# A change to a kernel

A Trainium2 kernel in raw Bass. Each change is traced through the code before it is run; then its result is given, and at the end why.

## The inputs

From the reference program:

~~~python
kernel_name = 'mk_flamingo_gated_d2_seqx_r4_b286a4'
~~~

The reference program's inputs, by name, type and shape:

~~~text
x: float32 [4, 1024, 256]
ctx_1024: float32 [4, 77, 256]
mask_BxS_ff1: float32 [4, 1024]
mask_BxS2_ik0: int32 [4, 77]
g_xattn: float32 [2]
g_ffn: float32 [2]
L0_xattn_Ws: float32 [256, 256]
L0_xattn_W: float32 [256, 256]
L0_xattn_w: float32 [256, 1]
L0_xattn_b: float32 [1, 256]
L0_xattn_Wcw: float32 [1, 256]
L0_xattn_bcw: float32 [1]
L0_xattn_Wcb: float32 [1, 256]
L0_xattn_bcb: float32 [1]
L0_ffn_W: float32 [256, 256]
L0_ffn_b: float32 [256]
L0_ffn_lora_down: float32 [4, 100]
L0_ffn_lora_up: float32 [50, 4]
L0_ffn_down_aux: float32 [100, 256]
L0_ffn_up_aux: float32 [256, 50]
L1_xattn_Wq: float32 [256, 256]
L1_xattn_bq: float32 [256]
L1_xattn_Wk: float32 [256, 256]
L1_xattn_bk: float32 [256]
L1_xattn_Wv: float32 [256, 256]
L1_xattn_bv: float32 [256]
L1_xattn_Wo: float32 [256, 256]
L1_xattn_bo: float32 [256]
L1_ffn_router_w: float32 [16, 256]
L1_ffn_bias: float32 [16]
L1_ffn_gate_w: float32 [16, 256, 256]
L1_ffn_up_w: float32 [16, 256, 256]
L1_ffn_down_w: float32 [16, 256, 256]
L1_ffn_sh_gate_w: float32 [256, 512]
L1_ffn_sh_up_w: float32 [256, 512]
L1_ffn_sh_down_w: float32 [512, 256]
~~~

## The kernel

This version passes the check below. Parts that the changes do not touch are left out, as marked.

~~~python
from contextlib import ExitStack
import numpy as np
import concourse.bass as bass
from concourse import mybir
F32 = mybir.dt.float32
F16 = mybir.dt.float16
I32 = mybir.dt.int32
ALU = mybir.AluOpType
ACT = mybir.ActivationFunctionType
AX = mybir.AxisListType.X
P = 128
D = 256
KC = D // P
B, S, TXT = 4, 1024, 77
TOK = 512
NT = TOK // P
STEPS = B * S // TOK
HALVES = S // TOK
HEADS, DH = 16, 16
# ... lines 20 to 25 left out
SL = 4 * GRP
E, NG, EPG, TOPG, TOPK = 16, 4, 4, 2, 4
EX = E + 2
NEG = -1e30
# ... lines 30 to 47 left out
class Step:
    def __init__(self, const, r=None):
        self.const, self.r, self.half = const, r, const % HALVES
# ... lines 51 to 56 left out
    def index(self):
        return self.const if self.r is None else self.r * 2 + self.const
# ... lines 59 to 73 left out
    def link(self, ins):
        ins.then_inc(self.sem, 1)
        self.n += 1
        self.eng.wait_ge(self.sem, self.at(self.per or 0, self.n))
def build(nc, a, out):
    ctx = ExitStack()
    with ctx:
        ctx.enter_context(nc.allow_non_contiguous_dma(reason="small vectors and matrices, once"))
        def sb(name, shape, dt=F32):
            return ctx.enter_context(nc.sbuf_tensor(name, shape, dt))
        def sem(name):
            return ctx.enter_context(nc.semaphore(name))
# ... lines 86 to 89 left out
        W0h, W0l, W1h, W1l, Wqh, Wql, Wkh, Wkl, Wvh, Wvl, Woh, Wol = (
            sb(n, [P, KC, D], F16) for n in ("W0h", "W0l", "W1h", "W1l", "Wqh", "Wql",
                                             "Wkh", "Wkl", "Wvh", "Wvl", "Woh", "Wol"))
        RWh, RWl = sb("RWh", [P, KC, E], F16), sb("RWl", [P, KC, E], F16)
        ident = sb("ident", [P, P])
# ... lines 95 to 98 left out
        text_bias = sb("text_bias", [P, KC, B * TXT])
# ... lines 100 to 103 left out
        coef_w, coef_b = sb("coef_w", [P, B, SL]), sb("coef_b", [P, B, SL])
        text_mask = sb("text_mask", [P, B, SL])
        ctxT_hi, ctxT_lo = sb("ctxT_hi", [P, KC, B * TXT], F16), sb("ctxT_lo", [P, KC, B * TXT], F16)
        gains = sb("gains", [P, 4])
        bcol = sb("bcol", [P, KC])
        bq, bk = sb("bq", [P, KC]), sb("bk", [P, KC])
        wc_cols = sb("wc_cols", [P, 2, KC])
        bc_row = sb("bc_row", [P, 2])
        b1_row, bo_row, bv_row = sb("b1_row", [P, D]), sb("bo_row", [P, D]), sb("bv_row", [P, D])
# ... lines 113 to 131 left out
        combine = sb("combine", [P, 2, NT, EX])
# ... lines 133 to 138 left out
        Ws = x_flat[:, 0:512].rearrange("p (k d) -> p k d", k=KC)
        ctx_rows = x_flat[:, 512:1536].rearrange("p (b d) -> p b d", b=B)
        ctxT = work[:, 0:KC * B * TXT].rearrange("p (k t) -> p k t", k=KC)
        o0 = KC * B * TXT
        mask_int = work[:, o0:o0 + B * TXT].bitcast(I32).rearrange("p (b t) -> p b t", b=B)
        o0 += B * TXT
        up_rows = work[:, o0:o0 + 100].rearrange("p (c u) -> p c u", c=2)
        lora_dT = work[:, o0 + 100:o0 + 104]
        lora_uT = work[:, o0 + 104:o0 + 154]
        down_aux = work[:, o0 + 154:o0 + 410]
        lora1 = work[:, o0 + 410:o0 + 666]
        lora2 = work[:, o0 + 666:o0 + 922]
        up_auxT = work[:, o0 + 922:o0 + 1178]
        rw_rows = work[:, o0 + 1178:o0 + 1434].rearrange("p (k d) -> p k d", k=KC)
# ... lines 153 to 168 left out
        small_stage = [t[:, h].rearrange("p k t -> p (k t)").bitcast(F32) for t in (eT_hi, eT_lo) for h in range(2)]
        small_stage += [t[:, :, :].rearrange("p k t -> p (k t)").bitcast(F32) for t in (qT_hi, qT_lo)]
        RING = len(stage)
        down_tmp = [(hid_hi, hid_lo, n) for n in range(4)]
        psF = ctx.enter_context(nc.psum_tensor("psF", [P, 3, 512], F32))
        psG = ctx.enter_context(nc.psum_tensor("psG", [P, 2, 512], F32))
        psU = ctx.enter_context(nc.psum_tensor("psU", [P, 2, 512], F32))
        psY = ctx.enter_context(nc.psum_tensor("psY", [P, 2, D], F32))
        RHO = 2
        consts = sem("consts")
# ... lines 179 to 181 left out
        text_loaded, wc_loaded, lora_loaded, rows_loaded = (
            sem(n) for n in ("text_loaded", "wc_loaded", "lora_loaded", "rows_loaded"))
        small_loaded = [sem(f"small_loaded{n}") for n in range(6)]
# ... lines 185 to 187 left out
        setup_pe, setup_dve, setup_act, setup_chain, pool_chain = (
            sem(n) for n in ("setup_pe", "setup_dve", "setup_act", "setup_chain", "pool_chain"))
# ... lines 190 to 192 left out
        feat_ready = sem("feat_ready")
# ... lines 194 to 271 left out
        def _(sp):
            def load_x(st):
                if st.const:
                    sp.wait_ge(xn_ready, st.at(3, -2))
                sp.dma_start(xin[:, :, :], xv[st.index()]).then_inc(x_loaded, 16)
            def load_scan(st):
                if st.const:
                    sp.wait_ge(xn_scan, st.at(1, 0))
                sp.dma_start(xscan[:, :, :], xv[st.index()]).then_inc(xscan_loaded, 16)
            load_scan(Step(0))
            sp.dma_start(ctx_rows[0:TXT], a["ctx_1024"].rearrange("b t d -> t b d")).then_inc(text_loaded, 16)
            sp.dma_start(Ws, w256(a["L0_xattn_Ws"])).then_inc(text_loaded, 16)
            sp.dma_start(wcol[:, :], a["L0_xattn_w"].rearrange("(k p) o -> p (k o)", p=P)).then_inc(text_loaded, 16)
            sp.dma_start(bcol[:, :], a["L0_xattn_b"].rearrange("o (k p) -> p (k o)", p=P)).then_inc(text_loaded, 16)
            smalls = ["L0_xattn_W", "L0_ffn_W", "L1_xattn_Wk", "L1_xattn_Wv", "L1_xattn_Wq", "L1_xattn_Wo"]
            for n, name in enumerate(smalls):
                dst = small_stage[n].rearrange("p (k d) -> p k d", k=KC)
                sp.dma_start(dst, w256(a[name])).then_inc(small_loaded[n], 16)
            for n, name in enumerate(("Wcw", "Wcb")):
                sp.dma_start(wc_cols[:, n, :], a[f"L0_xattn_{name}"].rearrange("o (k p) -> p (o k)", p=P)).then_inc(wc_loaded, 16)
            for n, name in enumerate(("bcw", "bcb")):
                sp.dma_start(bc_row[:, n:n + 1], a[f"L0_xattn_{name}"].partition_broadcast(P)).then_inc(wc_loaded, 16)
            sp.dma_start(mask_int, a["mask_BxS2_ik0"].partition_broadcast(P)).then_inc(wc_loaded, 16)
            sp.dma_start(up_rows, a["L0_ffn_up_aux"].rearrange("(c p) u -> p c u", p=P)).then_inc(lora_loaded, 16)
            sp.dma_start(lora_dT[0:100], a["L0_ffn_lora_down"].rearrange("r d -> d r")).then_inc(lora_loaded, 16)
            sp.dma_start(lora_uT[0:4], a["L0_ffn_lora_up"].rearrange("u r -> r u")).then_inc(lora_loaded, 16)
            sp.dma_start(down_aux[0:100], a["L0_ffn_down_aux"]).then_inc(lora_loaded, 16)
            sp.dma_start(rw_rows[0:E], a["L1_ffn_router_w"].rearrange("e (k p) -> e k p", k=KC)).then_inc(lora_loaded, 16)
            for n, name in enumerate(("g_xattn", "g_ffn")):
                sp.dma_start(gains[:, 2 * n:2 * n + 2], a[name].partition_broadcast(P)).then_inc(rows_loaded, 16)
            for dst, name in ((bq, "L1_xattn_bq"), (bk, "L1_xattn_bk")):
                sp.dma_start(dst[:, :], a[name].rearrange("(k p) -> p k", p=P)).then_inc(rows_loaded, 16)
            for dst, name in ((b1_row, "L0_ffn_b"), (bo_row, "L1_xattn_bo"), (bv_row, "L1_xattn_bv"), (rbias, "L1_ffn_bias")):
                sp.dma_start(dst[:, :], a[name].partition_broadcast(P)).then_inc(rows_loaded, 16)
            load_scan(Step(1))
            load_x(Step(0))
            for n in range(len(staged) + RING):
                if n >= RING:
                    sp.wait_ge(split_done, n - RING + 1)
                    e, what = staged[n - RING]
                    if what == "down":
                        src = down_tmp[e % 4]
                        sp.dma_start(down_dram[e, :, 0:TOK], src[0][:, e % 4, :]).then_inc(down_stored[e % 4], 16)
                        sp.dma_start(down_dram[e, :, TOK:2 * TOK], src[1][:, e % 4, :]).then_inc(down_stored[e % 4], 16)
# ... lines 316 to 318 left out
            for n in range(4):
                sp.wait_ge(down_stored[n], 32 * len(range(n, EX, 4)))
# ... lines 321 to 327 left out
            def rest(ex, load_next_scan=True, load_middle=True):
# ... lines 329 to 332 left out
                if ex.const:
                    before = Step(ex.const - 1, ex.r)
                    sp.wait_ge(y_used, before.at(HID, HID))
                    sp.dma_start(ov[before.index()], x[:, before.half]).then_inc(stored[before.half], 16)
                for e in range(3, EX):
# ... lines 338 to 351 left out
            for h in range(2):
                sp.wait_ge(stored[h], 16 * B)
        @block.gpsimd
        def _(pool):
            cn = Chain(pool, pool_chain)
            cn.begin(lambda per, k: k)
            cn.link(pool.memset(ident[:, :], 0.0))
            pool.affine_select(out=ident[:, :], in_=ident[:, :], compare_op=ALU.not_equal, fill=1.0,
                               base=0, pattern=[[-1, P]], channel_multiplier=1).then_inc(consts, 1)
            cn.link(pool.memset(wslide[:, :, :], 0.0))
            pool.wait_ge(text_loaded, 64)
            for k in range(KC):
                last = pool.tensor_tensor(wslide[:, k, 31:32], wslide[:, k, 31:32], wcol[:, k:k + 1], ALU.add)
            last.then_inc(consts, 1)
            cn.link(pool.memset(head_mask[:, :, :], 1.0))
            cn.link(pool.affine_select(out=head_mask[:, :, :], in_=head_mask[:, :, :], compare_op=ALU.is_ge, fill=0.0,
                                       base=0, pattern=[[-DH, HC], [0, TXT]], channel_multiplier=1))
            pool.affine_select(out=head_mask[:, :, :], in_=head_mask[:, :, :], compare_op=ALU.is_ge, fill=0.0,
                               base=DH - 1, pattern=[[DH, HC], [0, TXT]], channel_multiplier=-1).then_inc(consts, 1)
            cn.link(pool.memset(pair_mask[:, :, :, :], 1.0))
            cn.link(pool.affine_select(out=pair_mask[:, :, :, :], in_=pair_mask[:, :, :, :], compare_op=ALU.is_ge, fill=0.0,
                                       base=0, pattern=[[P, PCH], [-TXT, HC], [0, DH]], channel_multiplier=1))
            pool.affine_select(out=pair_mask[:, :, :, :], in_=pair_mask[:, :, :, :], compare_op=ALU.is_ge, fill=0.0,
                               base=TXT - 1, pattern=[[-P, PCH], [TXT, HC], [0, DH]], channel_multiplier=-1).then_inc(consts, 1)
            cn.link(pool.memset(head_sel[:, :, :, :], 0.0))
            pool.affine_select(out=head_sel[:, :, :, :], in_=head_sel[:, :, :, :], compare_op=ALU.not_equal, fill=1.0,
                               base=0, pattern=[[-HC, KC], [-1, HC], [0, TXT]], channel_multiplier=1).then_inc(consts, 1)
            cn.link(pool.memset(lower[:, :, :], 1.0))
            pool.affine_select(out=lower[:, :, :], in_=lower[:, :, :], compare_op=ALU.is_ge, fill=0.0,
                               base=-1, pattern=[[1, E], [-1, E]], channel_multiplier=0).then_inc(consts, 1)
            last = pool.tensor_copy(V_hi[:, :, :, P:P + HC], pair_mask[:, :, :, 0].unsqueeze(2).to_broadcast([P, PCH, KC, HC]))
            last.then_inc(consts, 1)
            pool.memset(peak[:, :, :], 0.0).then_inc(consts, 1)
            pool.memset(peakT[:, :], 0.0).then_inc(consts, 1)
            def slot(i, sc, st, ex):
                if ex and i % 3 > 0:
# ... lines 388 to 391 left out
                    pool.tensor_tensor(hid_lo[:, q % 4], tile3[:, q % 3], hid_hi[:, q % 4], ALU.subtract).then_inc(glo_done, 1)
                kst, k0 = kv_stage(i, sc, st)
                if kst and 0 <= k0 < KVN:
                    for n in range(2 * k0, min(2 * (k0 + 1), 9)):
                        pool.wait_ge(kv_hi, kst.batch_at(9, n + 1))
                        lo, hi, src = kv_parts(n)
                        pool.tensor_tensor(lo, src, hi, ALU.subtract).then_inc(kv_lo, 1)
                if st is None:
                    return
                for m in range(2 * PCH):
                    if i == SCORE_SLOTS[m]:
                        k, rows = m % PCH, ROWS[m % PCH]
                        pool.wait_ge(p_hi_ready, st.at(2 * PCH, m + 1))
                        pool.tensor_tensor(p_lo[0:rows, k], p32[0:rows, m % 2], p_hi[0:rows, k], ALU.subtract).then_inc(p_lo_ready, 1)
            run(pool, None, slot)
        @block.tensor
        def _(pe):
            def product(out_, terms):
                for n, (lh, ll, rh, rl) in enumerate(terms):
                    pe.matmul(out_, lh, rh, start=n == 0, stop=False)
                    pe.matmul(out_, lh, rl, start=False, stop=False)
                    last = pe.matmul(out_, ll, rh, start=False, stop=n == len(terms) - 1)
                return last
            def turn(out_, in_, rows=P):
                return pe.transpose(out_, in_, ident[0:rows, 0:rows])
            pe.wait_ge(consts, 1)
            pe.wait_ge(text_loaded, 64)
            for b in range(B):
# ... lines 420 to 456 stand in the diff
                    pe.wait_ge(lo_ready, ex.at(8, 8))
                if ex.const == 0 and f == 0:
                    pe.wait_ge(split_done, 3 * e + 2)
                if q >= 2 or ex.const:
                    pe.wait_ge(g_done, ex.at(HID, q - 1))
                for ps, wh, wl in ((psG, gate_hi, gate_lo), (psU, up_hi, up_lo)):
                    last = product(ps[:, f], [(wh[:, e, k, f * P:(f + 1) * P], wl[:, e, k, f * P:(f + 1) * P],
                                               eT_hi[:, ex.half, k], eT_lo[:, ex.half, k]) for k in range(KC)])
                last.then_inc(gu_ps, 1)
            def down_half(ex, e, hf):
                if hf == 0:
                    pe.wait_ge(glo_done, ex.at(HID, 2 * e + 2))
# ... lines 469 to 471 left out
                for t in (2 * hf, 2 * hf + 1):
                    last = product(psY[:, t % 2], [(hid_hi[:, (2 * e + f) % 4, t * P:(t + 1) * P],
# ... lines 474 to 476 left out
            def transpose_x(done):
                for c in range(KC):
                    for t in range(NT):
                        last = turn(psF[:, c, t * P:(t + 1) * P], xn[:, t, c * P:(c + 1) * P])
                    last.then_inc(done, 1)
            def rho_set(st, g, c):
                js = range(min(4, TXT - 4 * g))
                pe.wait_ge(h_ready, st.at(2 * TXT, 8 * g + (c + 1) * len(js)))
                for j in js:
                    n = 8 * g + c * len(js) + j
                    last = pe.matmul(psF[32 * j:32 * j + 32, RHO, :], wslide[:, c, 31 - g:63 - g], tanh_tiles[:, n % HRING],
                                     start=g == 0 and c == 0, stop=c == 1 and 4 * (g + 1) + j >= TXT)
                last.then_inc(rho_part, 1)
            def prelude(j, st):
                if j == NORM1T:
                    pe.wait_ge(xn_scan, st.at(1, 1))
                    if st.const == 1:
                        pe.wait_ge(kv_hi, 9)
# ... lines 495 to 508 stand in the diff
                        if s == 0:
                            if st.const == 0:
                                pe.wait_ge(consts, 2)
                            else:
                                pe.wait_ge(rhoT_ready, st.at(1, 0))
                        rho_set(st, s // 2, s % 2)
            def slot(i, sc, st, ex):
                if ex:
                    k = i % 3
                    due = halves_at(ex, i)
                    if due:
                        down_half(*due)
                    if k < 2:
                        gate_up(ex, 2 * (i // 3) + k)
                if sc:
# ... lines 524 to 531 stand in the diff
                        pe.wait_ge(ctx8_ready, kst.batch_at(1, 1))
                        if kst.const:
                            pe.wait_ge(sm_sub, kst.at(1, 1))
                        else:
                            pe.wait_ge(feat_ready, 2)
                    flat_hi = ctx8_hi.rearrange("p k h t -> p k (h t)")
                    flat_lo = ctx8_lo.rearrange("p k h t -> p k (h t)")
                    for n in range(2 * k0, min(2 * (k0 + 1), 9)):
                        if n >= 2:
                            pe.wait_ge(kv_hi, kst.batch_at(9, n - 1))
                        if n < 4:
                            c, hf = n // 2, n % 2
                            last = product(psF[:, n % 2, 0:PH], [(Wkh[:, k, c * P:(c + 1) * P], Wkl[:, k, c * P:(c + 1) * P],
                                                                  flat_hi[:, k, hf * PH:(hf + 1) * PH],
                                                                  flat_lo[:, k, hf * PH:(hf + 1) * PH]) for k in range(KC)])
                        else:
                            m = n - 4
                            rows = ROWS[m]
                            last = product(psF[0:rows, n % 2, 0:D], [(flat_hi[:, k, m * P:m * P + rows],
                                                                      flat_lo[:, k, m * P:m * P + rows],
                                                                      Wvh[:, k, :], Wvl[:, k, :]) for k in range(KC)])
# ... lines 553 to 555 left out
                if i == SOFT:
                    pe.wait_ge(rhoT_ready, st.at(1, 1))
                    if st.const < STEPS - 1:
                        pe.wait_ge(feat_ready, st.at(2, 4))
                    else:
                        pe.wait_ge(score_ready, st.at(1, 0))
                    for t in range(NT):
                        last = turn(psF[:, 0, t * P:(t + 1) * P], rhoT[:, t * P:(t + 1) * P])
# ... lines 564 to 571 left out
                if i == LIN:
                    pe.wait_ge(lo_ready, st.at(8, 2))
                    for t in range(NT):
                        last = product(psF[:, t // 2, t % 2 * D:t % 2 * D + D],
                                       [(xT_hi[:, k, t * P:(t + 1) * P], xT_lo[:, k, t * P:(t + 1) * P],
                                         W1h[:, k, :], W1l[:, k, :]) for k in range(KC)])
# ... lines 578 to 582 left out
                if i == QPROJ:
                    pe.wait_ge(lo_ready, st.at(8, 4))
                    for c in range(KC):
                        product(psF[:, c], [(Wqh[:, k, c * P:(c + 1) * P], Wql[:, k, c * P:(c + 1) * P],
                                             xT_hi[:, k], xT_lo[:, k]) for k in range(KC)]).then_inc(q_ps, 1)
                for u in range(8):
                    if i == PEAK_SLOTS[u]:
# ... lines 590 to 596 left out
                        for hf in range(2):
                            last = pe.matmul(psF[:, hf, 0:PH], qT_hi[:, c, t * P:(t + 1) * P],
                                             K_hi[:, c, hf * PH:(hf + 1) * PH], start=True, stop=True)
                        last.then_inc(peak_ps, 1)
                if i == PEAKT:
                    pe.wait_ge(peak_used, st.at(8, 8))
                    for t in range(NT):
                        last = pe.transpose(psF[0:32, 0, t * P:(t + 1) * P], peak[:, t, :], ident[:, :])
                    last.then_inc(peakT_ps, 1)
                for m in range(2 * PCH):
                    if i == SCORE_SLOTS[m]:
# ... lines 608 to 614 left out
                        dst = psF[0:rows, k % 2]
                        cut = slice(k * P, k * P + rows)
                        pe.matmul(dst, K_hi[:, c, cut], qT_hi[:, c], start=True, stop=False)
                        pe.matmul(dst, K_hi[:, c, cut], qT_lo[:, c], start=False, stop=False)
                        pe.matmul(dst, K_lo[:, c, cut], qT_hi[:, c], start=False, stop=False)
                        pe.matmul(dst, head_sel[:, c].rearrange("p h t -> p (h t)")[:, cut], peakT[:, :],
# ... lines 621 to 660 left out
        def _(act):
            def high_half(dst, ready, per, n, st, done):
                for c in range(KC):
                    act.wait_ge(ready, st.at(per, 2 * n + c + 1))
                    act.copy(dst[:, c], psF[:, c]).then_inc(done, 1)
# ... lines 666 to 668 left out
            def scan(i, st):
                for s in range(SETS):
                    if i == tanh_slots(st)[s]:
                        g, c = s // 2, s % 2
                        if s == 0:
                            act.wait_ge(feat_ready, st.at(2, 2))
                            if st.const:
                                act.wait_ge(rho_part, st.at(SETS, 0))
                            if st.const == 0:
                                act.wait_ge(rows_loaded, 128)
                                act.activation(gains[:, :], gains[:, :], ACT.Tanh).then_inc(setup_act, 1)
                        js = range(min(4, TXT - 4 * g))
# ... lines 681 to 686 left out
            def slot(i, sc, st, ex):
                if sc:
                    scan(i, sc)
                if ex:
                    if i % 3 > 0:
# ... lines 692 to 695 left out
                        else:
                            act.wait_ge(down_stored[q], 32 * len(range(q, EX, 4)))
                        act.copy(hid_hi[:, q % 4], tile3[:, q % 3]).then_inc(ghi_done, 1)
                    if i % 3 < 2:
# ... lines 700 to 705 left out
                        act.activation(tile3[:, q % 3], psG[:, q % 2], ACT.Tanh, scale=0.5).then_inc(tanh_done, 1)
                for phase, nx in preludes(i, sc):
# ... lines 708 to 726 left out
                if i == PEAKT:
                    act.wait_ge(peakT_ps, st.at(1, 1))
                    act.mul(peakT[0:32, :], psF[0:32, 0], -1.0).then_inc(peakT_ready, 1)
                for m in range(2 * PCH):
                    if i == SCORE_SLOTS[m]:
# ... lines 732 to 735 left out
                        act.activation(p32[0:rows, m % 2], psF[0:rows, k % 2], ACT.Exp).then_inc(p_ready, 1)
# ... lines 737 to 742 left out
                if i == ROUTE:
                    act.wait_ge(logit_ps, st.at(1, 1))
                    act.activation(rs[:, 0], psF[:, 0, 0:NT * E].rearrange("p (t e) -> p t e", t=NT), ACT.Tanh,
                                   scale=0.5).then_inc(score_ready, 1)
            run(act, prelude, slot)
        @block.vector
        def _(dve):
            su = Chain(dve, setup_chain)
            su.begin(lambda per, k: k)
            fr = Chain(dve, front_chain)
            rc = Chain(dve, route_chain)
            sn = Chain(dve, scan_chain)
            kv = Chain(dve, kv_chain)
            def split(ch, hi, lo, src):
                ch.link(dve.tensor_copy(hi, src))
                return dve.tensor_tensor(lo, src, hi, ALU.subtract)
# ... lines 759 to 807 stand in the diff
                if what == "down":
                    if e >= 4:
                        dve.wait_ge(down_stored[e % 4], 32 * (e // 4))
                    hi, lo, src = hid_hi[:, e % 4], hid_lo[:, e % 4], stage[n % RING]
                else:
                    hi, lo = (gate_hi, gate_lo) if what == "gate" else (up_hi, up_lo)
                    hi, lo, src = hi[:, e], lo[:, e], stage[n % RING].rearrange("p (k d) -> p k d", k=KC)
                split(su, hi, lo, src).then_inc(split_done, 1)
            def moments(ch, src, norm):
                mean = norm[:, 0]
                for t in range(NT):
                    last = dve.bn_stats(stats[:, t, :], src[:, t, :])
                ch.link(last)
                dve.tensor_tensor(mean, stats[:, :, 1], stats[:, :, 4], ALU.add)
                dve.tensor_tensor(dif[:, :], stats[:, :, 1], stats[:, :, 4], ALU.subtract)
                ch.link(dve.tensor_tensor(veps[:, :], stats[:, :, 2], stats[:, :, 5], ALU.add))
                dve.tensor_scalar(mean, mean, 0.5, None, ALU.mult)
                dve.tensor_tensor(dif[:, :], dif[:, :], dif[:, :], ALU.mult)
                ch.link(dve.tensor_scalar(veps[:, :], veps[:, :], 1.0 / D, EPS, ALU.mult, ALU.add))
                ch.link(dve.scalar_tensor_tensor(out=veps[:, :], in0=dif[:, :], scalar=0.25, in1=veps[:, :],
                                                 op0=ALU.mult, op1=ALU.add))
            def inverse_root(ch, rstd):
                ch.link(dve.tensor_scalar(rstd.bitcast(I32), veps[:, :].bitcast(I32), -0.5, 1597463007.0,
                                          ALU.mult, ALU.add))
                for _ in range(3):
                    ch.link(dve.tensor_tensor(nwt[:, :], rstd, rstd, ALU.mult))
                    ch.link(dve.scalar_tensor_tensor(out=nwt[:, :], in0=nwt[:, :], scalar=-0.5, in1=veps[:, :],
                                                     op0=ALU.mult, op1=ALU.mult))
                    ch.link(dve.scalar_tensor_tensor(out=rstd, in0=nwt[:, :], scalar=1.5, in1=rstd,
                                                     op0=ALU.add, op1=ALU.mult))
            def normalise(ch, src, norm, done):
                inverse_root(ch, norm[:, 1])
                for t in range(NT):
                    last = dve.tensor_scalar(xn[:, t, :], src[:, t, :], norm[:, 0, t:t + 1], norm[:, 1, t:t + 1],
                                             ALU.subtract, ALU.mult)
                last.then_inc(done, 1)
            def low_half(hi, lo, ready, per, n, st, done):
                for c in range(KC):
                    dve.wait_ge(ready, st.at(per, 2 * n + c + 1))
                    dve.tensor_tensor(lo[:, c], psF[:, c], hi[:, c], ALU.subtract).then_inc(done, 1)
            def compare(v, n, a_, b_):
                mine = v.unsqueeze(3).to_broadcast([P, NT, n, n])
                theirs = v.unsqueeze(2).to_broadcast([P, NT, n, n])
                low = lower[:, 0:n, 0:n].unsqueeze(1).to_broadcast([P, NT, n, n])
                dve.tensor_tensor(a_, theirs, mine, ALU.is_gt)
                fr.link(dve.tensor_tensor(b_, theirs, mine, ALU.is_equal))
                fr.link(dve.tensor_tensor(b_, b_, low, ALU.mult))
            def count(dst, a_, b_):
                fr.link(dve.tensor_tensor(a_, a_, b_, ALU.add))
                fr.link(dve.tensor_reduce(dst, a_, AX, ALU.add))
            def route(part, st):
                score, biased = rs[:, 1], rs[:, 2]
                by = biased.rearrange("p t (g n) -> p t g n", g=NG)
                if part == 0:
                    dve.wait_ge(score_ready, st.at(1, 1))
                    fr.link(dve.tensor_scalar(score, rs[:, 0], 0.5, 0.5, ALU.mult, ALU.add))
                    fr.link(dve.tensor_tensor(biased, score, rbias[:, :].unsqueeze(1).to_broadcast([P, NT, E]), ALU.add))
                    group_part(by)
                if part == 1:
                    compare(rs[:, 6], E, rank_a, rank_b)
                if part == 2:
                    count(rs[:, 7], rank_a, rank_b)
            def group_part(by):
# ... lines 871 to 881 left out
                fr.link(dve.tensor_tensor(gscore, top, second, ALU.add))
# ... lines 883 to 885 left out
                fr.link(dve.tensor_scalar(chosen, grank, float(TOPG), None, ALU.is_lt))
                fr.link(dve.tensor_scalar(off, chosen, 1.0, None, ALU.subtract))
                masked = rs[:, 6].rearrange("p t (g n) -> p t g n", g=NG)
                fr.link(dve.tensor_tensor(masked, by, chosen.unsqueeze(3).to_broadcast([P, NT, NG, EPG]), ALU.mult))
                fr.link(dve.tensor_tensor(masked, masked, off.unsqueeze(3).to_broadcast([P, NT, NG, EPG]), ALU.add))
            def choose(st):
                rc.begin(st.at)
                score = rs[:, 1]
                rc.link(dve.tensor_scalar(rs[:, 8], rs[:, 7], float(TOPK), None, ALU.is_lt))
                rc.link(dve.tensor_tensor(rs[:, 9], rs[:, 8], score, ALU.mult))
                total, scale = rs[:, 10, :, 0], rs[:, 10, :, 1]
                rc.link(dve.tensor_reduce(total, rs[:, 9], AX, ALU.add))
                rc.link(dve.tensor_scalar(total, total, 1e-20, None, ALU.add))
                rc.link(dve.reciprocal(scale, total))
                rc.link(dve.tensor_scalar(scale, scale, 0.5 * SCALE, gains[:, 3:4], ALU.mult, ALU.mult))
                rc.link(dve.tensor_tensor(combine[:, st.half, :, 0:E], rs[:, 9],
                                          scale.unsqueeze(2).to_broadcast([P, NT, E]), ALU.mult))
                rc.end()
            def add_y(ex, e, hf):
                dve.wait_ge(y_ps, ex.at(HID, 2 * e + hf + 1))
                if e:
                    dve.wait_ge(y_used, ex.at(HID, 2 * (e - 1) + hf + 1))
                for t in (2 * hf, 2 * hf + 1):
                    xt = x[:, ex.half, t]
                    last = dve.scalar_tensor_tensor(out=xt, in0=psY[:, t % 2], scalar=combine[:, ex.half, t, e:e + 1],
                                                    in1=xt, op0=ALU.mult, op1=ALU.add)
                last.then_inc(y_used, 1)
            def prelude(j, st):
                if j == NORM1:
                    sn.begin(st.at)
                    dve.wait_ge(xscan_loaded, st.at(16, 16))
                    moments(sn, xscan, scan_norm[:, st.half])
# ... lines 918 to 926 stand in the diff
                    dve.wait_ge(feat_ps, st.at(1, 1))
                    dve.tensor_copy(feat[:, :, :], psF[:, 0:KC]).then_inc(feat_ready, 1)
                    dve.tensor_copy(text_now[:, :, :], text_bias[:, :, bass.ds(st.batch() * TXT, TXT)]).then_inc(feat_ready, 1)
# ... lines 930 to 937 stand in the diff
                if ex:
                    e, k = i // 3, i % 3
                    due = halves_at(ex, i)
                    if due:
                        add_y(*due)
                    if k < 2:
                        q = 2 * e + k
                        dve.wait_ge(tanh_done, ex.at(HID, q + 1))
                        dve.scalar_tensor_tensor(out=tile3[:, q % 3], in0=tile3[:, q % 3], scalar=1.0, in1=psG[:, k],
# ... lines 947 to 958 stand in the diff
                    prelude(phase, nx)
                kst, k0 = kv_stage(i, sc, st)
                if kst and k0 == -2:
                    kv.begin(kst.batch_at)
                    t0 = kst.batch() * TXT
                    for dst, src in ((ctx8_hi, ctxT_hi), (ctx8_lo, ctxT_lo)):
                        for k2 in range(KC):
                            s = src[:, k2, bass.ds(t0, TXT)].unsqueeze(1).to_broadcast([P, HC, TXT])
                            last = dve.tensor_copy(dst[:, k2], s)
                    last.then_inc(ctx8_ready, 1)
                if kst and 0 <= k0 < KVN:
                    for n in range(2 * k0, min(2 * (k0 + 1), 9)):
                        lo, hi, tmp = kv_parts(n)
# ... lines 972 to 974 left out
                        if n < 4:
                            c, hf = n // 2, n % 2
                            mask = head_mask[:, HC // 2 * hf:HC // 2 * (hf + 1)].rearrange("p h t -> p (h t)")
                            kv.link(dve.scalar_tensor_tensor(out=tmp, in0=psF[:, n % 2, 0:PH], scalar=bk[:, c:c + 1], in1=mask,
                                                             op0=ALU.add, op1=ALU.mult))
                        else:
                            m, rows = n - 4, ROWS[n - 4]
                            kv.link(dve.tensor_tensor(kv32[0:rows, n % 2, 0:D], psF[0:rows, n % 2, 0:D], bv_row[0:rows, :],
                                                      ALU.add))
                            mask = pair_mask[0:rows, m].rearrange("p h d -> p (h d)").unsqueeze(1).to_broadcast([rows, KC, P])
                            kv.link(dve.tensor_tensor(tmp, tmp, mask, ALU.mult))
                        dve.tensor_copy(hi, tmp).then_inc(kv_hi, 1)
# ... lines 987 to 992 left out
                if i == SOFT:
                    dve.wait_ge(rho_ps, st.at(1, 1))
                    rho = psF[:, 0].rearrange("p (t j i) -> p t j i", t=NT, j=4)[:, :, :, 0:GRP]
                    mask = text_mask[:, bass.ds(b, 1), :].rearrange("p b (j i) -> p b j i", j=4).to_broadcast([P, NT, 4, GRP])
                    fr.link(dve.tensor_tensor(sm[:, 0].rearrange("p t (j i) -> p t j i", j=4), rho, mask, ALU.add))
                    fr.link(dve.tensor_reduce(smax[:, :], sm[:, 0], AX, ALU.max))
                    dve.tensor_tensor(sm[:, 1], sm[:, 0], smax[:, :].unsqueeze(2).to_broadcast([P, NT, SL]),
                                      ALU.subtract).then_inc(sm_sub, 1)
                if i == SOFT + 1:
                    dve.wait_ge(sm_exp, st.at(1, 1))
                    dve.tensor_reduce(sden[:, :], sm[:, 2], AX, ALU.add)
                    for n, coef in enumerate((coef_w, coef_b)):
                        cf = coef[:, bass.ds(b, 1), :].to_broadcast([P, NT, SL])
                        fr.link(dve.tensor_tensor(sm[:, n], sm[:, 2], cf, ALU.mult))
                        fr.link(dve.tensor_reduce(snum[:, n], sm[:, n], AX, ALU.add))
                    fr.link(dve.reciprocal(sden[:, :], sden[:, :]))
                    dve.tensor_tensor(film[:, :, :], snum[:, :, :], sden[:, :].unsqueeze(1).to_broadcast([P, 2, NT]),
                                      ALU.mult).then_inc(film_in, 1)
                if i == FILM:
                    dve.wait_ge(film_ready, st.at(1, 1))
                    mean, rstd = scan_norm[:, st.half, 0], scan_norm[:, st.half, 1]
                    fr.link(dve.tensor_scalar(film[:, :, :], film[:, :, :], gains[:, 0:1], None, ALU.mult))
                    fr.link(dve.tensor_tensor(film[:, 0], film[:, 0], rstd, ALU.mult))
                    fr.link(dve.tensor_tensor(nwt[:, :], film[:, 0], mean, ALU.mult))
                    dve.tensor_scalar(film[:, 0], film[:, 0], 1.0, None, ALU.add)
                    fr.link(dve.tensor_tensor(film[:, 1], film[:, 1], nwt[:, :], ALU.subtract))
                if i == X1:
# ... lines 1020 to 1022 left out
                    for t in range(NT):
                        last = dve.tensor_scalar(xs[:, t], xin[:, t], film[:, 0, t:t + 1], film[:, 1, t:t + 1],
                                                 ALU.mult, ALU.add)
# ... lines 1026 to 1031 left out
                if i == LN2T:
                    low_half(xT_hi, xT_lo, hi_ready, 8, 0, st, lo_ready)
                    fr.link(dve.tensor_tensor(xs, xs, b1_row[:, :].unsqueeze(1).to_broadcast([P, NT, D]), ALU.add))
                if i == LIN:
                    for j in range(2):
                        dve.wait_ge(lin_ps, st.at(2, j + 1))
                        xj = xs[:, 2 * j:2 * j + 2].rearrange("p t d -> p (t d)")
                        last = dve.scalar_tensor_tensor(out=xj, in0=psF[:, j], scalar=gains[:, 2:3], in1=xj,
                                                        op0=ALU.mult, op1=ALU.add)
# ... lines 1041 to 1043 left out
                if i == QPROJ:
                    for c in range(KC):
                        dve.wait_ge(q_ps, st.at(2, c + 1))
                        dve.tensor_scalar(xn_t[:, c], psF[:, c], float(DH) ** -0.5, bq[:, c:c + 1], ALU.mult,
                                          ALU.add).then_inc(q32_ready, 1)
                    for c in range(KC):
                        dve.wait_ge(q_hi, st.at(2, c + 1))
                        dve.tensor_tensor(qT_lo[:, c], xn_t[:, c], qT_hi[:, c], ALU.subtract).then_inc(q_lo, 1)
# ... lines 1052 to 1112 left out
~~~

## The check

Each version is built for the chip and then run in the instruction-level simulator with its race detector on. The run must end, and the outputs must be finite and agree with the reference within bounds. A version can fail by a data race, a semaphore race, a deadlock, NaN or inf, wrong values, a read of memory that it has not written, or a refusal by the build. The simulator fills memory that was never written with NaN and refuses most reads of bytes that still belong to an earlier tile. The race detector takes semaphore waits and drains, with what follows from them, as order. Queue order serves between TensorE's matmuls and transposes, except in the row-tile case below; on another engine it does not order a compute instruction's write after an earlier compute instruction's read, whatever the distance. It also counts as data races, when nothing orders them, two engines on one PSUM bank and 32-partition quadrant, reads included; two matmuls from different row tiles of one tiling mode into one bank and quadrant; and two Pool instructions in which different Q7 cores both read or both write the same 16 partitions, the cores being counted from each operand's start partition. A wait on an engine's compute instruction covers its earlier compute instructions. Most reads of SBUF or PSUM bytes last written under another tensor's name are refused, padding included.

## Change 1, to the kernel above

~~~diff
--- before.py
+++ after.py
@@ -420,37 +420,42 @@
                 for k in range(KC):
                     last = turn(psG[:, k, b * TXT:(b + 1) * TXT], ctx_rows[0:TXT, b, k * P:(k + 1) * P], TXT)
             last.then_inc(setup_pe, 1)
-            pe.wait_ge(setup_dve, 1)
-            for c in range(KC):
-                for k in range(KC):
-                    last = pe.matmul(psU[:, c, 0:B * TXT], Ws[:, k, c * P:(c + 1) * P], ctxT[:, k, :],
-                                     start=k == 0, stop=k == KC - 1)
-            last.then_inc(setup_pe, 1)
-            def setup_rest():
-                pe.wait_ge(wc_loaded, 80)
-                for n in range(2):
+            def setup(part):
+                if part == 0:
+                    pe.wait_ge(setup_dve, 2)
+                    for c in range(KC):
+                        for k in range(KC):
+                            last = pe.matmul(psU[:, c, 0:B * TXT], Ws[:, k, c * P:(c + 1) * P], ctxT[:, k, :],
+                                             start=k == 0, stop=k == KC - 1)
+                    last.then_inc(setup_pe, 1)
+                if part == 1:
+                    pe.wait_ge(wc_loaded, 80)
+                    for n in range(2):
+                        for k in range(KC):
+                            last = pe.matmul(psG[:, n, 0:B * TXT], wc_cols[:, n, k:k + 1].to_broadcast([P, P]), ctxT[:, k, :],
+                                             start=k == 0, stop=k == KC - 1)
+                    last.then_inc(setup_pe, 1)
+                if part == 2:
+                    pe.wait_ge(lora_loaded, 80)
+                    pe.wait_ge(feat_ready, 2)
+                    for c in range(2):
+                        pe.transpose(psY[0:50, 0, c * P:(c + 1) * P], up_rows[:, c, :], ident[:, :])
                     for k in range(KC):
-                        last = pe.matmul(psG[:, n, 0:B * TXT], wc_cols[:, n, k:k + 1].to_broadcast([P, P]), ctxT[:, k, :],
-                                         start=k == 0, stop=k == KC - 1)
-                last.then_inc(setup_pe, 1)
-                pe.wait_ge(lora_loaded, 80)
-                pe.wait_ge(feat_ready, 2)
-                for c in range(2):
-                    pe.transpose(psY[0:50, 0, c * P:(c + 1) * P], up_rows[:, c, :], ident[:, :])
-                for k in range(KC):
-                    turn(psY[:, 1, 128 + k * E:128 + (k + 1) * E], rw_rows[0:E, k, :], E)
-                pe.matmul(psF[0:4, 0, 0:D], lora_dT[0:100, :], down_aux[0:100, :], start=True, stop=True).then_inc(setup_pe, 1)
-                pe.wait_ge(setup_dve, 4)
-                pe.matmul(psF[0:50, 0, 0:D], lora_uT[0:4, 0:50], lora1[0:4, :], start=True, stop=True).then_inc(setup_pe, 1)
-                pe.wait_ge(setup_dve, 5)
-                pe.wait_ge(small_loaded[1], 16)
-                wnat = small_stage[1].rearrange("p (o d) -> p o d", o=2)
-                for k in range(KC):
-                    pe.matmul(psU[:, k, 0:D], lora2[0:50, k * P:(k + 1) * P], up_auxT[0:50, :], start=True, stop=False)
-                    for o in range(2):
-                        last = pe.matmul(psU[:, k, o * P:(o + 1) * P], wnat[:, o, k * P:(k + 1) * P], ident[:, :],
-                                         start=False, stop=o == 1)
-                last.then_inc(setup_pe, 1)
+                        turn(psY[:, 1, 128 + k * E:128 + (k + 1) * E], rw_rows[0:E, k, :], E)
+                    pe.matmul(psF[0:4, 0, 0:D], lora_dT[0:100, :], down_aux[0:100, :], start=True, stop=True).then_inc(setup_pe, 1)
+                if part == 3:
+                    pe.wait_ge(setup_dve, 4)
+                    pe.matmul(psF[0:50, 0, 0:D], lora_uT[0:4, 0:50], lora1[0:4, :], start=True, stop=True).then_inc(setup_pe, 1)
+                if part == 4:
+                    pe.wait_ge(setup_dve, 5)
+                    pe.wait_ge(small_loaded[1], 16)
+                    wnat = small_stage[1].rearrange("p (o d) -> p o d", o=2)
+                    for k in range(KC):
+                        pe.matmul(psU[:, k, 0:D], lora2[0:50, k * P:(k + 1) * P], up_auxT[0:50, :], start=True, stop=False)
+                        for o in range(2):
+                            last = pe.matmul(psU[:, k, o * P:(o + 1) * P], wnat[:, o, k * P:(k + 1) * P], ident[:, :],
+                                             start=False, stop=o == 1)
+                    last.then_inc(setup_pe, 1)
             def gate_up(ex, q):
                 e, f = q // 2, q % 2
                 if q == 0:
@@ -495,14 +500,18 @@
                     if st.const >= 2:
                         pe.wait_ge(score_ready, st.at(1, -1))
                     transpose_x(xT_scan)
+                    if st.const == 0:
+                        setup(0)
                 if j == FEAT:
                     if st.const == 0:
-                        pe.wait_ge(setup_dve, 3)
+                        pe.wait_ge(setup_dve, 1)
                     pe.wait_ge(lo_scan, st.at(2, 2))
                     for c in range(KC):
                         last = product(psF[:, c], [(W0h[:, k, c * P:(c + 1) * P], W0l[:, k, c * P:(c + 1) * P],
                                                     xT_hi[:, k], xT_lo[:, k]) for k in range(KC)])
                     last.then_inc(feat_ps, 1)
+                    if st.const == 0:
+                        setup(1)
             def scan(i, st):
                 for s in range(SETS):
                     if i == tanh_slots(st)[s] + 1:
@@ -524,8 +533,8 @@
                     scan(i, sc)
                 for phase, nx in preludes(i, sc):
                     prelude(phase, nx)
-                if sc and sc.const == 0 and i == 3:
-                    setup_rest()
+                if sc and sc.const == 0 and i in (2, 6, 9):
+                    setup((2, 6, 9).index(i) + 2)
                 kst, k0 = kv_stage(i, sc, st)
                 if kst and 0 <= k0 < KVN:
                     if k0 == 0:
@@ -759,49 +768,55 @@
             su.link(dve.memset(coef_w[:, :, :], 0.0))
             su.link(dve.memset(coef_b[:, :, :], 0.0))
             su.link(dve.memset(text_mask[:, :, :], -3e38))
-            def setup_text():
-                dve.wait_ge(setup_pe, 1)
-                su.link(dve.tensor_copy(ctxT, psG[:, :, 0:B * TXT]))
-                split(su, ctxT_hi[:, :, :], ctxT_lo[:, :, :], ctxT).then_inc(setup_dve, 1)
-                dve.wait_ge(setup_pe, 2)
-                dve.wait_ge(text_loaded, 64)
-                for c in range(KC):
-                    last = dve.tensor_scalar(text_bias[:, c, :], psU[:, c, 0:B * TXT], bcol[:, c:c + 1], None, ALU.add)
-                last.then_inc(setup_dve, 1)
-                dve.wait_ge(small_loaded[0], 16)
-                split(su, W0h[:, :, :], W0l[:, :, :], small_stage[0].rearrange("p (k d) -> p k d", k=KC)).then_inc(setup_dve, 1)
-            def setup_rest():
-                def by_slot(dst, src, op):
-                    whole = TXT // 4
-                    d = dst.rearrange("p (j i) -> p i j", j=4)
-                    op(d[:, 0:whole, :], src[:, 0:4 * whole].rearrange("p (i j) -> p i j", j=4))
-                    su.link(op(d[:, whole, 0:TXT - 4 * whole], src[:, 4 * whole:TXT]))
-                dve.wait_ge(setup_pe, 3)
-                dve.wait_ge(wc_loaded, 80)
-                for b in range(B):
-                    for n, dst in enumerate((coef_w, coef_b)):
-                        by_slot(dst[:, b], psG[:, n, b * TXT:(b + 1) * TXT], lambda d, s: dve.tensor_copy(d, s))
-                    by_slot(text_mask[:, b], mask_int[:, b],
-                            lambda d, s: dve.tensor_scalar(d, s, 1.0, -NEG, ALU.subtract, ALU.mult))
-                dve.wait_ge(setup_pe, 4)
-                dve.tensor_copy(up_auxT[0:50, :], psY[0:50, 0, :])
-                split(su, RWh[:, :, :], RWl[:, :, :], psY[:, 1, 128:128 + KC * E].rearrange("p (k e) -> p k e", k=KC))
-                dve.tensor_copy(lora1[0:4, :], psF[0:4, 0, 0:D]).then_inc(setup_dve, 1)
-                dve.wait_ge(setup_pe, 5)
-                dve.tensor_copy(lora2[0:50, :], psF[0:50, 0, 0:D]).then_inc(setup_dve, 1)
-                for n, (hi, lo) in ((2, (Wkh, Wkl)), (3, (Wvh, Wvl)), (4, (Wqh, Wql)), (5, (Woh, Wol))):
-                    dve.wait_ge(small_loaded[n], 16)
-                    split(su, hi[:, :, :], lo[:, :, :], small_stage[n].rearrange("p (k d) -> p k d", k=KC))
-                dve.wait_ge(setup_pe, 6)
-                split(su, W1h[:, :, :], W1l[:, :, :], psU[:, :, 0:D]).then_inc(setup_dve, 1)
-                dve.wait_ge(setup_act, 1)
-                dve.wait_ge(rows_loaded, 128)
-                dve.tensor_scalar(b1_row[:, :], b1_row[:, :], gains[:, 2:3], None, ALU.mult)
-                dve.tensor_scalar(bo_row[:, :], bo_row[:, :], gains[:, 1:2], None, ALU.mult)
-                dve.tensor_scalar(bq[:, :], bq[:, :], float(DH) ** -0.5, None, ALU.mult)
-                su.link(dve.memset(combine[:, :, :, E:EX], 0.5))
-                su.link(dve.tensor_scalar(combine[:, :, :, E:EX], combine[:, :, :, E:EX], gains[:, 3:4], None, ALU.mult))
-                dve.wait_ge(consts, 9)
+            def by_slot(dst, src, op):
+                whole = TXT // 4
+                d = dst.rearrange("p (j i) -> p i j", j=4)
+                op(d[:, 0:whole, :], src[:, 0:4 * whole].rearrange("p (i j) -> p i j", j=4))
+                su.link(op(d[:, whole, 0:TXT - 4 * whole], src[:, 4 * whole:TXT]))
+            def setup(part):
+                if part == 0:
+                    dve.wait_ge(small_loaded[0], 16)
+                    split(su, W0h[:, :, :], W0l[:, :, :],
+                          small_stage[0].rearrange("p (k d) -> p k d", k=KC)).then_inc(setup_dve, 1)
+                    dve.wait_ge(setup_pe, 1)
+                    su.link(dve.tensor_copy(ctxT, psG[:, :, 0:B * TXT]))
+                    split(su, ctxT_hi[:, :, :], ctxT_lo[:, :, :], ctxT).then_inc(setup_dve, 1)
+                if part == 1:
+                    dve.wait_ge(setup_pe, 2)
+                    dve.wait_ge(text_loaded, 64)
+                    for c in range(KC):
+                        last = dve.tensor_scalar(text_bias[:, c, :], psU[:, c, 0:B * TXT], bcol[:, c:c + 1], None, ALU.add)
+                    last.then_inc(setup_dve, 1)
+                if part == 2:
+                    dve.wait_ge(setup_pe, 3)
+                    dve.wait_ge(wc_loaded, 80)
+                    for b in range(B):
+                        for n, dst in enumerate((coef_w, coef_b)):
+                            by_slot(dst[:, b], psG[:, n, b * TXT:(b + 1) * TXT], lambda d, s: dve.tensor_copy(d, s))
+                        by_slot(text_mask[:, b], mask_int[:, b],
+                                lambda d, s: dve.tensor_scalar(d, s, 1.0, -NEG, ALU.subtract, ALU.mult))
+                    for n, (hi, lo) in ((2, (Wkh, Wkl)), (3, (Wvh, Wvl)), (4, (Wqh, Wql)), (5, (Woh, Wol))):
+                        dve.wait_ge(small_loaded[n], 16)
+                        split(su, hi[:, :, :], lo[:, :, :], small_stage[n].rearrange("p (k d) -> p k d", k=KC))
+                if part == 3:
+                    dve.wait_ge(setup_pe, 4)
+                    dve.tensor_copy(up_auxT[0:50, :], psY[0:50, 0, :])
+                    split(su, RWh[:, :, :], RWl[:, :, :], psY[:, 1, 128:128 + KC * E].rearrange("p (k e) -> p k e", k=KC))
+                    dve.tensor_copy(lora1[0:4, :], psF[0:4, 0, 0:D]).then_inc(setup_dve, 1)
+                if part == 4:
+                    dve.wait_ge(setup_pe, 5)
+                    dve.tensor_copy(lora2[0:50, :], psF[0:50, 0, 0:D]).then_inc(setup_dve, 1)
+                if part == 5:
+                    dve.wait_ge(setup_pe, 6)
+                    split(su, W1h[:, :, :], W1l[:, :, :], psU[:, :, 0:D]).then_inc(setup_dve, 1)
+                    dve.wait_ge(setup_act, 1)
+                    dve.wait_ge(rows_loaded, 128)
+                    dve.tensor_scalar(b1_row[:, :], b1_row[:, :], gains[:, 2:3], None, ALU.mult)
+                    dve.tensor_scalar(bo_row[:, :], bo_row[:, :], gains[:, 1:2], None, ALU.mult)
+                    dve.tensor_scalar(bq[:, :], bq[:, :], float(DH) ** -0.5, None, ALU.mult)
+                    su.link(dve.memset(combine[:, :, :, E:EX], 0.5))
+                    su.link(dve.tensor_scalar(combine[:, :, :, E:EX], combine[:, :, :, E:EX], gains[:, 3:4], None, ALU.mult))
+                    dve.wait_ge(consts, 9)
             def split_expert(n):
                 e, what = staged[n]
                 dve.wait_ge(stage_loaded[n % RING], 16 * (n // RING + 1))
@@ -918,9 +933,11 @@
                 if j == NORM1 + 1:
                     normalise(sn, xscan, scan_norm[:, st.half], xn_scan)
                     if st.const == 0:
-                        setup_text()
+                        setup(0)
                 if j == NORM1T:
                     low_half(xT_hi, xT_lo, hi_scan, 2, 0, st, lo_scan)
+                    if st.const == 0:
+                        setup(1)
                 if j == COPY:
                     if st.const:
                         dve.wait_ge(h_ready, st.at(2 * TXT, 0))
@@ -930,8 +947,8 @@
                     sn.end()
             def scan(i, st):
                 if st.const == 0:
-                    if i == 0:
-                        setup_rest()
+                    if i in (0, 3, 6, 10):
+                        setup((0, 3, 6, 10).index(i) + 2)
                     for n in range(len(staged) * i // (SLOTS - 3), min(len(staged) * (i + 1) // (SLOTS - 3), len(staged))):
                         split_expert(n)
             def slot(i, sc, st, ex):
@@ -947,12 +964,12 @@
                                                  op0=ALU.add, op1=ALU.mult).then_inc(v_done, 1)
                         dve.wait_ge(v_done, ex.at(HID, q + 1))
                         dve.tensor_tensor(tile3[:, q % 3], tile3[:, q % 3], psU[:, k], ALU.mult).then_inc(g_done, 1)
-                if ex and i == 0:
-                    choose(ex)
                 if st and i == 0:
                     fr.begin(st.at)
                     dve.wait_ge(rho_part, st.at(SETS, SETS))
                     dve.tensor_copy(rhoT, psF[:, RHO]).then_inc(rhoT_ready, 1)
+                if ex and i == 0:
+                    choose(ex)
                 if sc:
                     scan(i, sc)
                 for phase, nx in preludes(i, sc):
~~~

### Trace

1. The hunks, in order.
 - PE, lines 420-456: the straight-line setup becomes `setup(part)`. Part 0 (psU text product) now waits `setup_dve` 2, formerly 1. Part 1 is the psG product, part 2 the transposes and the psF product, part 3 the second psF product, part 4 psU.
 - PE prelude: `setup(0)` follows `transpose_x` in NORM1T. FEAT waits `setup_dve` 1, formerly 3. `setup(1)` follows `feat_ps`.
 - PE slot: parts 2, 3, 4 at i = 2, 6, 9 of scan step 0, formerly all at i = 3.
 - DVE, lines 759-807: `setup(part)`, with the W0 split first, then ctxT, then text_bias; part 2 holds coef, mask and the Wk/Wv/Wq/Wo splits.
 - DVE prelude: part 0 after `normalise`, part 1 after `low_half` in NORM1T.
 - DVE scan: parts 2 to 5 at i = 0, 3, 6, 10.
 - DVE slot: `choose(ex)` moves behind the rhoT copy.

2. Renumbered `setup_dve`. New increments: 1 = W0 lo, 2 = ctxT lo, 3 = text_bias, 4 = lora1, 5 = lora2, 6 = W1 lo. PE part 0 reads `ctxT` and waits 2: ctxT is written under `su.link` before increment 2, so it is covered. FEAT reads W0h and W0l and waits 1: the hi copy is linked and the lo write carries the increment. PE part 3 reads `lora1` after 4, part 4 reads `lora2` and `up_auxT` after 5. All five agree. Any wait on `setup_dve` in left-out lines still finds 6 meaning W1 last.

3. `setup_pe` in PE order: 1 ctx transposes, 2 psU (NORM1T), 3 psG (FEAT), 4 at i = 2, 5 at i = 6, 6 at i = 9. DVE waits 1 in part 0, 2 in part 1, 3 in part 2, 4 in part 3, 5 in part 4, 6 in part 5. The values match.

4. Can the two queues lock? PE NORM1T waits `xn_scan` (DVE NORM1+1, before its `setup(0)`), transposes, then waits `setup_dve` 2, which DVE gives once `setup_pe` 1 and `small_loaded[0]` arrive. DVE NORM1T waits `hi_scan` from ACT, which needs only the transposes, and then `setup_pe` 2, already issued. PE FEAT waits `lo_scan` 2, given before DVE part 1. PE part 1 waits only `wc_loaded`. In the slots: DVE i = 0 needs pe 3; PE i = 2 needs `feat_ready` 2; DVE i = 3 needs pe 4; PE i = 6 needs dve 4; DVE i = 6 needs pe 5; PE i = 9 needs dve 5; DVE i = 10 needs pe 6. Each wait points backwards along the pair, so no cycle shows in the printed lines.

5. PSUM banks. psG: DVE's ctxT copy reads it before `setup_dve` 2, which PE passes ahead of the part 1 write. psU: DVE's text_bias reads it; PE part 4 writes it after `setup_dve` 5. psF bank 0: part 2 overwrites feat after `feat_ready` 2, following DVE's copy. Part 3 overwrites `psF[0:4, 0]` after `setup_dve` 4, incremented by the reader itself. psY is read by DVE in part 3, whose RW split precedes the lora1 increment. No unordered bank pair appears here; where the kv and step 1 prelude slots fall relative to i = 6 stands in left-out lines.

6. Who orders text_bias on its way to its reader? DVE part 1 writes `text_bias[:, c, :]` twice, the last with `then_inc(setup_dve, 1)`, value 3. There is no `su.link` on either. The reader is on the same engine, in COPY: `dve.tensor_copy(text_now[:, :, :], text_bias[:, :, bass.ds(st.batch() * TXT, TXT)])`, which for step 0 reads columns 0 to 76 of both c, bytes just written.
 Before the change three things stood between, one of them `lo_scan`, which `low_half` then issued after text_bias and FEAT waited for. The W0 split followed text_bias, and its `ch.link(dve.tensor_copy(hi, src))` made DVE wait on its own later instruction, which covers earlier ones. FEAT also waited `setup_dve` 3, so `feat_ps` carried the order as well.
 After the change the W0 split sits in part 0, ahead of text_bias, and FEAT waits only 1.

7. Does any remaining wait restore it? DVE after the text_bias writes, step 0: the `if st.const` wait on `h_ready` is skipped; then `dve.wait_ge(feat_ps, st.at(1, 1))`. What precedes `feat_ps` on PE in the prelude: `xn_scan`, `setup_dve` 2, `setup_dve` 1, `lo_scan` 2. DVE issues `lo_scan` in `low_half`, before text_bias. PE's `setup_pe` 2 precedes text_bias and says nothing of its completion. So `feat_ps` can be reached with text_bias still in flight: text_bias waits for the short psU product and FEAT does not wait for text_bias. The first wait on value 3 or more is PE part 3, at slot i = 6, far too late.
 Only the `feat` copy lies between writer and reader on the queue. The Trainium skill's VectorE page says that the drain after each op does not make a same-engine read-after-write safe without a semaphore. It also says that one intervening DVE op removed the stale read in its measurement, so silicon might return right numbers. The check, however, takes only semaphore waits and drains as order outside TensorE, and the kernel's own chains link many such dependencies. The pair is unordered. `sn.end()` comes after the read in the phase.

8. Similar exposures elsewhere. ctxT lo in part 0 has no link, but its later reader on DVE (the ctx8 copies) comes after part 2's many `by_slot` links. coef and text_mask end in links. `up_auxT` and lora1 are read by PE behind `setup_dve`. b1_row, bo_row and bq are followed by two `su.link`s in part 5. W0 lo is covered for PE by value 1.

9. The `choose` move. `fr.begin(st.at)` and the rhoT copy touch the front chain, psF bank 2 and rhoT; choose uses rs, combine and the route chain. rs rows 1 and 7 were written earlier under fr links, and route of the new step comes in later slots, after rc links. No new hazard shows in the printed lines; the bodies of `begin` and `end` are left out.

10. Weighing. The counts, the banks and the wait cycle close. The one open place is text_bias to text_now in step 0, where three covers were lost together: the W0 split's link, FEAT's wait for 3, and the order through `lo_scan`, now issued before text_bias. It is present on every schedule, being an absence of any ordering edge, and is met in the very first prelude. The values would probably be right, so the forecast is a reported data race in SBUF. The remaining doubt is whether the detector counts a same-queue read-after-write with one instruction between.

Verdict before the run: it fails with a data race (chance of passing: 10 in 100).

### Result

The version failed with a data race.

~~~text
RaceCondition: Single-core race (core 0)
READ(text_bias) without proper synchronization with prior op WRITE(text_bias) which is DVE instruction #36, but this READ is only synchronized with DVE instructions through #35.
Prior Instruction I-14825 : DVE TensorScalarPtr wait:S[text_loaded]>=64 out=[dt.float32@text_bias_set:[[616, 128], [1, 308]]] in=[dt.float32@psU_set:[[1024, 128], [1, 308]], dt.float32@bcol_set:[[2, 128], [1, 1]]] op0=AluOpType.add reverse0=False op1=AluOpType.bypass reverse1=False apply_transpose=False is_tensor_scalar_addr=False is_scalar_tensor_tensor=False is_tensor_tensor_scan=False negate_second_output=False 
Current Instruction I-14829 : DVE TensorCopy out=[dt.float32@text_now_set:[[154, 128], [1, 154]]] in=[dt.float32@text_bias_set:[[616, 128], [308, 2], [1, 77]]]  update:S[feat_ready]++1
~~~

## Trying a fix

Steps 6 and 7 already name this fault. Instruction #36 of the message is the last `text_bias` write (I-14825); the read is the `text_now` copy (I-14829), ordered only through #35. Waiting for `setup_dve` 3 in `COPY` orders it, with `FEAT` left at 1.

~~~diff
--- before.py
+++ after.py
@@ -943,4 +943,6 @@
                         dve.wait_ge(h_ready, st.at(2 * TXT, 0))
                     dve.wait_ge(feat_ps, st.at(1, 1))
+                    if st.const == 0:
+                        dve.wait_ge(setup_dve, 3)
                     dve.tensor_copy(feat[:, :, :], psF[:, 0:KC]).then_inc(feat_ready, 1)
                     dve.tensor_copy(text_now[:, :, :], text_bias[:, :, bass.ds(st.batch() * TXT, TXT)]).then_inc(feat_ready, 1)
~~~

Value 3 is the increment on the last `text_bias` write, so the wait covers both halves before `text_now` reads them. That write precedes the wait on the same queue and needs only `setup_pe` 2, issued in `NORM1T`, so no cycle arises; increment 4 comes after the wait. No count or space changes. The remaining risk is a race this one hid, likely around psF or the overlaid staging buffers, whose slots rest on left-out lines. Chance of passing: 77 in 100.

The patched version passed the check.

The pass, not run on a chip, confirms that waiting for `setup_dve` 3 cures the fault; the race feared in psF or the staging buffers, a guess at left-out lines, did not appear. "#36 of the message is the last `text_bias` write" is false: I-14825 carries the `text_loaded` wait and no increment of `setup_dve`, so it is the c = 0 write, the first of the two. The wait for 3 covers it as well, since it is earlier on the same engine than the write that increments. Nor does the write need only `setup_pe` 2: part 1 also waits for `text_loaded` 64, which comes from DMAs that PE has already waited for, so there is still no cycle. The wait also holds back the `feat` copy, which needs no `text_bias`; it could stand between the two copies.

## Why change 1 failed

The rule is the check's: outside TensorE, only semaphore waits and drains, with what follows from them, are order, so a DVE read needs one after the DVE write. Before the change the W0 split's link and FEAT's wait for 3 gave it. Harm on a chip is unclear: the VectorE page calls such a read unsafe, yet one intervening op removed the stale read in its measurements.

The trace in hindsight. The forecast of a data race was right. Steps 6 and 7 decided it and hold: they named the pair, the lost waits, and `feat_ps` as reaching back only to `lo_scan`.

One count in step 2 is off: its "All five agree" follows only four waits on `setup_dve`, in PE part 0, FEAT, part 3 and part 4, and those four do agree.

The result settles the doubt of step 10: the detector does count a same-queue read-after-write with an instruction between. The patched version's pass supports steps 4, 5 and 8 as far as the simulator goes. Steps 5 and 9 rested partly on left-out lines, the slot placement and the bodies of `begin` and `end`.

To carry over. When setup work on one engine is reordered and a semaphore's values are renumbered, list for each moved write the later link or wait that used to cover its same-engine reader, and check that some wait covering the write still stands before the read.
